# A change to a kernel

A Trainium2 kernel in raw Bass. Each change is traced through the code before it is run; then its result is given, and at the end why.

## The inputs

From the reference program:

~~~python
kernel_name = 'mk_seq_postln_d1_jaxref_r8_452bc5'
~~~

The reference program's inputs, by name, type and shape:

~~~text
L0_attn_x: float32 [4, 1024, 128]
L0_attn_delta: float32 [128, 2, 1]
L0_attn_alpha: float32 [128, 2, 1]
L0_attn_beta: float32 [128, 2, 1]
L0_attn_gamma: float32 [128, 2]
L0_attn_omega: float32 [128]
L0_ffn_router_w: float32 [8, 128]
L0_ffn_router_b: float32 [8]
L0_ffn_w1: float32 [8, 512, 128]
L0_ffn_b1: float32 [8, 512]
L0_ffn_w2: float32 [8, 128, 512]
L0_ffn_b2: float32 [8, 128]
L0_ffn_ln_w: float32 [128]
L0_ffn_ln_b: float32 [128]
~~~

## The kernel

This version passes the check below. Parts that the changes do not touch are left out, as marked.

~~~python
import math
from contextlib import ExitStack
import concourse.bass as bass
from concourse import mybir
f32 = mybir.dt.float32
f32r = mybir.dt.float32r
bf16 = mybir.dt.bfloat16
i32 = mybir.dt.int32
ALU = mybir.AluOpType
ACT = mybir.ActivationFunctionType
AX = mybir.AxisListType
P = 128
BATCH, SEQ, D = 4, 1024, 128
T = BATCH * SEQ
E, FF, TOP = 8, 512, 2
FC = FF // P
CH = 2 * P
NCH = T // CH
NT = T // P
CB = SEQ // CH
SCALE = math.sqrt(0.5)
LN_EPS, FFN_EPS = 1e-5, 1e-12
BIG = 3.0e38
GROUPS = [4, 8, 14, 6]
G = len(GROUPS)
T0 = [sum(GROUPS[:g]) for g in range(G + 1)]
SLOTS = [TOP * m + E - 1 for m in GROUPS]
N0 = [sum(SLOTS[:g]) for g in range(G + 1)]
NS = N0[G]
PAIRS = NS // 2
assert T0[G] == NT and NS % 2 == 0 and all(m % 2 == 0 for m in GROUPS)
SCHEDULE = [
    ("A", 0, 2), ("R", 0), ("A", 2, 2),
    ("AC", 0, 2, 4), ("RC", 1, 2), ("AC", 4, 7, 6), ("RC", 2, 11), ("AC", 13, 3, 13), ("RC", 3, 16),
    ("C", 18, 6), ("DC", 24, 6, 0), ("C", 30, 9), ("DC", 39, 7, 6),
    ("D", 13),
]
POOL = [("a", 0), ("a", 1), ("S", 0, 0, 4), ("a", 2), ("S", 0, 4, 4), ("a", 3), ("a", 4), ("a", 5)]
POOL += [("S", 1, 0, 4), ("a", 6), ("S", 1, 4, 6), ("a", 7), ("S", 1, 10, 6)] + [("a", a) for a in range(8, 13)]
POOL += [("S", 2, 0, 6), ("a", 13), ("S", 2, 6, 6), ("a", 14), ("S", 2, 12, 6), ("a", 15), ("S", 2, 18, 10)]
POOL += [("g", 0), ("g", 1), ("S", 3, 0, 12), ("n", 0), ("n", 1), ("g", 2), ("p", 0), ("n", 2)]
for _d in range(3, 6):
    POOL += [("g", _d), ("p", _d - 2), ("n", _d)]
POOL += [("p", 4), ("p", 5), ("g", 6), ("g", 7), ("n", 6), ("n", 7)]
for _d in range(6, 11):
    POOL += [("p", _d), ("g", _d + 2), ("n", _d + 2)]
POOL += [("p", 11), ("p", 12), ("g", 13), ("n", 13), ("g", 14), ("n", 14), ("p", 13), ("g", 15), ("n", 15)]
POOL += [("p", 14), ("p", 15), ("p", 16)]
PREP_DVE = 12
def at_least(eng, sem, value):
    if not (isinstance(value, int) and value <= 0):
        eng.wait_ge(sem, value)
def repeat(eng, lo, hi, body):
    if hi - lo <= 1:
        for i in range(lo, hi):
            body(i)
    else:
        with eng.Fori(lo, hi) as i:
            body(i)
def segment(eng, n, body, last_apart=False, first=1):
    for i in range(first):
        body(i)
    hi = n - 1 if last_apart and n > 1 else n
    repeat(eng, first, hi, body)
    if hi < n:
        body(n - 1)
def ema_moe_kernel(nc, xT, prm, rows, rwT, w1T, w2T, b1, b2, out):
    xs_dram = nc.dram_tensor("slots_in", [NS * P, D], f32).ap()
    y_dram = nc.dram_tensor("slots_out", [NS * P, D], f32).ap()
    bias_dram = nc.dram_tensor("bias_parts", [3, E * FF + E * D], bf16).ap()
    ctx = ExitStack()
    with ctx:
        def sb(name, shape, dt=f32):
            return ctx.enter_context(nc.sbuf_tensor(name, shape, dt))
        def sem(name):
            return ctx.enter_context(nc.semaphore(name))
        x_sb = sb("x_sb", [P, T])
        x2 = sb("x2", [P, NT, D])
        w1h, w1l = sb("w1h", [P, E * FF], f32r), sb("w1l", [P, E * FF], f32r)
        w2 = sb("w2", [P, E * FF])
        yg = sb("yg", [P, NCH, 2 * TOP, D])
        stage = yg[:, :, :, :].rearrange("p a b c -> p (a b c)")
        bias = sb("bias", [P, 2, E, FF], bf16)
        b1_rows, b2_rows = (bias[:, k].rearrange("p e f -> p (e f)") for k in range(2))
        bcol = sb("bcol", [P, 40])
        bpart = sb("bpart", [P, 3, 40], bf16)
# ... lines 87 to 90 left out
        zeros = sb("zeros", [P, 8 * D])
        ident, centre = sb("ident", [P, P]), sb("centre", [P, P])
        ones, before = sb("ones", [P, P], bf16), sb("before", [P, P], bf16)
# ... lines 94 to 100 left out
        M = max(GROUPS)
# ... lines 102 to 111 left out
        slotf = sb("slotf", [P, TOP, M])
        slots = sb("slots", [P, TOP, NT], i32)
# ... lines 114 to 117 left out
        JM = max(SLOTS)
        jidx, ecmp, esum = sb("jidx", [1, JM]), sb("ecmp", [1, JM, E]), sb("esum", [1, JM])
        eid = sb("eid", [1, PAIRS + 1, 4], i32)
# ... lines 121 to 129 left out
        def pb(name):
            return ctx.enter_context(nc.psum_tensor(name, [P, 512], f32))
# ... lines 132 to 135 left out
        pace = sb("pace", [P, 1])
        stok = bank_a[:, 0:CH]
        raw = bank_a[:, CH:CH + 2 * E]
        prm_in, row_in, rw_in, b_in = sem("prm_in"), sem("row_in"), sem("rw_in"), sem("b_in")
        x_in = [sem(f"x_in{k}") for k in range(4)]
        w_in = [sem(f"w_in{k}") for k in range(4)]
        bias_out, bias_back, cleared = sem("bias_out"), sem("bias_back"), sem("cleared")
        const = sem("const")
        pa_tanh = sem("pa_tanh")
        prep = sem("prep")
        rwc_ps = sem("rwc_ps")
        whigh, wlow = sem("whigh"), sem("wlow")
        h1_ready, h2_ready, carry_ready = sem("h1_ready"), sem("h2_ready"), sem("carry_ready")
        t1_ready, t2_ready, v_ready, th_ready = sem("t1_ready"), sem("t2_ready"), sem("v_ready"), sem("th_ready")
        p_ready, s_ready, stok_ready = sem("p_ready"), sem("s_ready"), sem("stok_ready")
        st_ready, mv_ready, ve_ready, rs_ready = sem("st_ready"), sem("mv_ready"), sem("ve_ready"), sem("rs_ready")
        x2_ready = sem("x2_ready")
        route = sem("route")
        both_ready, counted, rd_ready, rth_ready = sem("both_ready"), sem("counted"), sem("rd_ready"), sem("rth_ready")
        slots_ready = sem("slots_ready")
        scattered = [sem(f"scattered{k}") for k in range(G)]
        xs_in, xsT_ready, xh_ready, xl_ready = sem("xs_in"), sem("xsT_ready"), sem("xh_ready"), sem("xl_ready")
        z_ready, g_ready, gT_ready = sem("z_ready"), sem("g_ready"), sem("gT_ready")
        gt_ready, y_ready, y_moved = sem("gt_ready"), sem("y_ready"), sem("y_moved")
        y_out = sem("y_out")
        gathering = [sem(f"gathering{k}") for k in range(2)]
# ... lines 162 to 168 left out
        def _(sp):
            sp.dma_start(prm_sb[:], prm).then_inc(prm_in, 16)
            XP = T // 4
            sp.dma_start(x_sb[:, 0:XP], xT[:, 0:XP]).then_inc(x_in[0], 16)
            sp.dma_start(rw_sb[:], rwT).then_inc(rw_in, 16)
            sp.dma_start(row_sb[:], rows.to_broadcast([P, E + 2 * D])).then_inc(row_in, 16)
            sp.dma_start(bcol[:, 0:32], b1).then_inc(b_in, 16)
            sp.dma_start(bcol[:, 32:40], b2).then_inc(b_in, 16)
            sp.wait_ge(const, 1)
            for n in range(0, NS, 8):
                k = min(8, NS - n)
                sp.dma_start(xs_dram[n * P:(n + k) * P, :].rearrange("(p r) d -> p (r d)", p=P),
                             zeros[:, 0:k * D]).then_inc(cleared, 16)
                if n == 8:
                    sp.dma_start(x_sb[:, XP:2 * XP], xT[:, XP:2 * XP]).then_inc(x_in[1], 16)
                    for k in range(4):
                        cols = slice(k * 2048, (k + 1) * 2048)
                        if k < 2:
                            sp.dma_start(stage[:, cols], w1T[:, cols]).then_inc(w_in[k], 16)
                        else:
                            cols = slice((k - 2) * 2048, (k - 1) * 2048)
                            sp.dma_start(w2[:, cols], w2T[:, cols]).then_inc(w_in[k], 16)
                    for k in range(2, 4):
                        sp.dma_start(x_sb[:, k * XP:(k + 1) * XP], xT[:, k * XP:(k + 1) * XP]).then_inc(x_in[k], 16)
                    sp.wait_ge(prep, PREP_DVE)
                    for r in range(3):
                        sp.dma_start(bias_dram[r, 0:E * FF].rearrange("(p c) -> p c", p=P),
                                     bpart[:, r, 0:32]).then_inc(bias_out, 16)
                        sp.dma_start(bias_dram[r, E * FF:].rearrange("(p c) -> p c", p=P),
                                     bpart[:, r, 32:40]).then_inc(bias_out, 16)
                    sp.wait_ge(bias_out, 6 * 16)
                    sp.wait_ge(const, 3)
                    sp.dma_start(b1_rows[0:3, :], bias_dram[:, 0:E * FF]).then_inc(bias_back, 16)
                    sp.dma_start(bias[0:3, 1, :, 0:D], bias_dram[:, E * FF:].rearrange("r (e d) -> r e d", e=E))\
                        .then_inc(bias_back, 16)
            def load(b):
                at_least(sp, xsT_ready, b)
                sp.dma_start(xs[:], xs_dram[bass.ds(b * 2 * P, 2 * P), :].rearrange("(k p) d -> p k d", p=P))\
                    .then_inc(xs_in, 16)
            def store_y(b):
                sp.wait_ge(y_moved, 2 * b + 2)
                sp.dma_start(y_dram[bass.ds(b * 2 * P, 2 * P), :].rearrange("(k p) d -> p k d", p=P), y_sb[:])\
                    .then_inc(y_out, 16)
            def store_o(d):
                sp.wait_ge(o_ready, d + 1)
                sp.dma_start(out[bass.ds(d * CH, CH), :].rearrange("(k p) d -> p k d", p=P), o_sb[:])\
                    .then_inc(o_out, 16)
            def group_wait(b):
                for k in range(G):
                    if N0[k] // 2 == b:
                        sp.wait_ge(scattered[k], 16 * TOP * GROUPS[k])
            first_of = [N0[k] // 2 for k in range(G)]
            def pairs(b0, n, d0=None):
                at = b0
                while at < b0 + n:
# ... lines 224 to 226 left out
                    while end < b0 + n and end + 2 not in first_of and (end + 2 < PAIRS) == (at + 2 < PAIRS) \
                            and at >= 1 and (d0 != 0 or at >= b0 + 2):
                        end += 1
                    def body(b, at=at):
                        if at + 2 < PAIRS:
                            load(b + 2)
                        if at >= 1:
                            store_y(b - 1)
                        if d0 is not None and not (d0 == 0 and at < b0 + 2):
                            store_o(b - b0 + d0 - 2)
# ... lines 237 to 241 left out
            for seg in SCHEDULE:
# ... lines 243 to 251 left out
                elif seg[0] == "D":
                    repeat(sp, seg[1] - 2, NCH, store_o)
            sp.wait_ge(o_out, 16 * NCH)
        @block.gpsimd
        def _(pool):
            pool.memset(zeros[:], 0.0).then_inc(const, 1)
            pool.memset(b1_rows, 0.0).then_inc(const, 1)
            pool.memset(bias[:, 1, :, 0:D], 0.0).then_inc(const, 1)
            pool.memset(ident[:], 0.0).then_inc(const, 1)
            pool.memset(ones[:], 1.0).then_inc(const, 1)
            pool.wait_ge(const, 5)
            pool.affine_select(out=ident[:], in_=ident[:], compare_op=ALU.not_equal, fill=1.0, base=0,
                               pattern=[[-1, P]], channel_multiplier=1).then_inc(const, 1)
            pool.affine_select(out=before[:], in_=ones[:], compare_op=ALU.is_gt, fill=0.0, base=0,
                               pattern=[[1, P]], channel_multiplier=-1).then_inc(const, 1)
            pool.memset(power[:], -0.5).then_inc(const, 1)
            imprecise = dict(channel_multiplier=0, allow_small_or_imprecise_dtypes=True)
            pool.iota(rev[:], pattern=[[-1, E]], base=E, **imprecise).then_inc(const, 1)
            pool.iota(k128[:], pattern=[[P, M]], base=0, **imprecise).then_inc(const, 1)
            pool.iota(jidx[:], pattern=[[1, JM]], base=0, **imprecise).then_inc(const, 1)
            def scatter(gr, k0, n):
                if k0 == 0:
                    pool.wait_ge(slots_ready, gr + 1)
                    if gr == 0:
                        pool.wait_ge(cleared, 16 * -(-NS // 8))
                for k in range(k0, k0 + n):
                    t, top = T0[gr] + k // TOP, k % TOP
                    pool.indirect_dma_start(
                        out=xs_dram, out_offset=bass.IndirectOffsetOnAxis(ap=slots[:, top, t:t + 1], axis=0),
                        in_=x2[:, t, :], in_offset=None, bounds_check=NS * P - 1, oob_is_err=False,
                    ).then_inc(scattered[gr], 16)
            def gather(d):
                written = next(N0[gr + 1] * P for gr in range(G) if 2 * d < T0[gr + 1])
                for gr in range(G):
                    if 2 * d == T0[gr]:
                        pool.wait_ge(y_out, 16 * ((N0[gr + 1] - 1) // 2 + 1))
                if d >= 2:
                    pool.wait_ge(gathering[d % 2], 64 * (d // 2))
                for k in range(2):
                    for top in range(TOP):
                        pool.indirect_dma_start(
                            out=yg[:, d, 2 * k + top, :], out_offset=None, in_=y_dram[0:written, :],
                            in_offset=bass.IndirectOffsetOnAxis(ap=slots[:, top, 2 * d + k:2 * d + k + 1], axis=0),
                            bounds_check=written - 1, oob_is_err=False,
                        ).then_inc(gathering[d % 2], 16)
            for item in POOL:
                kind, d = item[0], item[1]
                if kind == "a":
                    pool.wait_ge(ve_ready, d + 1)
                    pool.tensor_tensor(rs_a[:], ve_a[:], power[:, 0:2], ALU.pow).then_inc(rs_ready, 1)
                elif kind == "S":
                    scatter(*item[1:])
                elif kind == "g":
                    gather(d)
                elif kind == "n":
                    pool.wait_ge(gathering[d % 2], 64 * (d // 2 + 1))
                    pool.engine_nop().then_inc(gathered, 1)
                else:
                    pool.wait_ge(dvar_ready, d + 1)
                    pool.tensor_tensor(rs_d[:], ve_d[:], power[:], ALU.pow).then_inc(drs_ready, 1)
        @block.scalar
        def _(act):
            act.wait_ge(prm_in, 16)
            act.activation(pa[:], prm_sb[:, 0:4], ACT.Tanh, scale=0.5).then_inc(pa_tanh, 1)
            def split_high():
                for k in range(2):
                    cols = slice(k * 2048, (k + 1) * 2048)
                    act.wait_ge(w_in[k], 16)
                    act.activation(w1h[:, cols], stage[:, cols], ACT.Copy).then_inc(whigh, 1)
            def scale_h1(a):
                act.wait_ge(h1_ready, a + 1)
                if isinstance(a, int) and a == 0:
                    act.wait_ge(prep, 6)
                else:
                    act.wait_ge(t2_ready, a)
                act.activation(t1[:], h[:, 0, :], ACT.Copy, scale=cf[:, 0:1]).then_inc(t1_ready, 1)
            def tanh_v(a):
                act.wait_ge(v_ready, a + 1)
                at_least(act, p_ready, a)
                act.activation(th[:], v[:], ACT.Tanh).then_inc(th_ready, 1)
            def high_x(b):
                act.wait_ge(xsT_ready, b + 1)
                act.activation(xh[:], bank_x[:, 0:2 * P], ACT.Copy).then_inc(xh_ready, 1)
            def gelu(n, k):
                act.wait_ge(z_ready, n + 1)
                act.activation(g[k][:], bank_z[k][:], ACT.Gelu).then_inc(g_ready, 1)
            def move_g(n, k):
                act.wait_ge(gT_ready, n + 1)
                act.activation(gt[k][:], bank_g[k][:], ACT.Copy).then_inc(gt_ready, 1)
            def move_y(n, k, first=False):
                act.wait_ge(y_ready, n + 1)
                if k == 0 and not first:
                    act.wait_ge(y_out, 8 * n)
                act.activation(y_sb[:, k, :], bank_y[k][:, 0:D], ACT.Copy).then_inc(y_moved, 1)
            def pair(b, a=None):
                first, last = isinstance(b, int) and b == 0, isinstance(b, int) and b == PAIRS - 1
                if a is not None:
                    scale_h1(a)
                gelu(2 * b, 0)
                if not first:
                    move_g(2 * b - 1, 1)
                if a is not None:
                    tanh_v(a)
                if not last:
                    high_x(b + 1)
                gelu(2 * b + 1, 1)
                move_g(2 * b, 0)
                if not first:
                    move_y(2 * b - 2, 0, first=isinstance(b, int) and b == 1)
                    move_y(2 * b - 1, 1)
            groups_routed = 0
            for seg in SCHEDULE:
                kind = seg[0]
                if kind == "A":
                    repeat(act, seg[1], seg[1] + 1, lambda a: (scale_h1(a), tanh_v(a)))
                    repeat(act, seg[1] + 1, seg[1] + seg[2], lambda a: (scale_h1(a), tanh_v(a)))
                elif kind in ("R", "RC"):
                    gr = seg[1]
                    if kind == "RC":
                        pair(seg[2])
                        pair(seg[2] + 1)
                    act.wait_ge(rd_ready, gr + 1)
                    act.activation(rth[:, 0:GROUPS[gr]], rd[:, 0:GROUPS[gr]], ACT.Tanh, scale=0.5)\
                        .then_inc(rth_ready, 1)
                    if gr == 0:
                        split_high()
                elif kind == "AC":
                    _, b0, n, a0 = seg
                    if b0 == 0:
                        high_x(0)
                    segment(act, n, lambda i, b0=b0, a0=a0: pair(b0 + i, a0 + i), first=2 if b0 == 0 else 1)
                elif kind == "C":
                    segment(act, seg[2], lambda i, b0=seg[1]: pair(b0 + i), seg[1] + seg[2] == PAIRS)
                elif kind == "DC":
                    _, b0, n, d0 = seg
                    segment(act, n, lambda i, b0=b0: pair(b0 + i), b0 + n == PAIRS)
                    if b0 + n == PAIRS:
# ... lines 389 to 392 left out
        def _(pe):
            pe.wait_ge(prep, 7)
            pe.wait_ge(rw_in, 16)
            pe.matmul(bank_a[:, 0:E], centre[:], rw_sb[:], start=True, stop=True).then_inc(rwc_ps, 1)
            pe.wait_ge(prep, 8)
            def turn_s(a):
                pe.wait_ge(s_ready, a + 1)
                at_least(pe, x2_ready, a)
                for k in range(2):
                    pe.transpose(stok[:, k * P:(k + 1) * P], s[:, k * P:(k + 1) * P], ident[:])
                for k in range(2):
                    last = pe.matmul(raw[:, k * E:(k + 1) * E], s[:, k * P:(k + 1) * P], rwc[:], start=True, stop=True)
                last.then_inc(stok_ready, 1)
            def turn_x(b):
                pe.wait_ge(xs_in, 16 * (b + 1))
                at_least(pe, xl_ready, b)
                for k in range(2):
                    last = pe.transpose(bank_x[:, k * P:(k + 1) * P], xs[:, k, :], ident[:])
                last.then_inc(xsT_ready, 1)
            def experts(b):
                _, values = nc.values_load_multi_w_load_instructions(
                    eid[0:1, bass.ds(b, 1), :], engines=[mybir.EngineType.PE], min_val=0, max_val=(E - 1) * FF,
                    skip_runtime_bounds_check_because="counts of experts, kept to E - 1 by a minimum on the chip")
                return values
            def up(b, k, e):
                cols = bass.ds(e, FF)
                if k == 0:
                    pe.wait_ge(xl_ready, b + 1)
                at_least(pe, g_ready, 2 * b + k - 1)
                xhk, xlk = xh[:, k * P:(k + 1) * P], xl[:, k * P:(k + 1) * P]
                zb = bank_z[k][:]
                pe.matmul(zb, xhk, w1h[:, cols], start=True, stop=False)
                pe.matmul(zb, xhk, w1l[:, cols], start=False, stop=False)
                pe.matmul(zb, xlk, w1h[:, cols], start=False, stop=False)
                pe.matmul(zb, ones[:], b1_rows[:, cols], start=False, stop=True).then_inc(z_ready, 1)
            def turn_g(n, k):
                pe.wait_ge(g_ready, n + 1)
                at_least(pe, gt_ready, n - 1)
                for c in range(FC):
                    last = pe.transpose(bank_g[k][:, c * P:(c + 1) * P], g[k][:, c * P:(c + 1) * P], ident[:])
                last.then_inc(gT_ready, 1)
            def down(n, k, e):
                pe.wait_ge(gt_ready, n + 1)
                at_least(pe, y_moved, n - 1)
                yb = bank_y[k][:, 0:D]
                for c in range(FC):
                    pe.matmul(yb, gt[k][:, c * P:(c + 1) * P], w2[:, bass.ds(e + c * P, P)],
                              start=(c == 0), stop=False)
                pe.matmul(yb, ones[:], b2_rows[:, bass.ds(e, D)], start=False, stop=True)\
                    .then_inc(y_ready, 1)
            def pair(b, a=None):
                first, last = isinstance(b, int) and b == 0, isinstance(b, int) and b == PAIRS - 1
                before0, before1, own0, own1 = experts(b)
                up(b, 0, own0)
                if not first:
                    turn_g(2 * b - 1, 1)
                    down(2 * b - 2, 0, before0)
                up(b, 1, own1)
                if not last:
                    turn_x(b + 1)
                turn_g(2 * b, 0)
                if not first:
                    down(2 * b - 1, 1, before1)
                if a is not None:
                    turn_s(a)
            for seg in SCHEDULE:
# ... lines 459 to 461 left out
                elif kind in ("R", "RC"):
                    gr = seg[1]
                    m = GROUPS[gr]
                    if kind == "RC":
                        pair(seg[2])
                    pe.wait_ge(both_ready, gr + 1)
                    pe.wait_ge(x2_ready, T0[gr + 1] // 2)
                    mm = both[:].rearrange("p t e -> p (t e)")[:, 0:m * E]
                    pe.matmul(bank_a[:, 0:m * E], before[:], mm, start=True, stop=True)
                    pe.matmul(bank_a[:, P:P + m * E], ones[:], mm, start=True, stop=True).then_inc(counted, 1)
                    if kind == "RC":
                        pair(seg[2] + 1)
                    pe.wait_ge(slots_ready, gr + 1)
                elif kind == "AC":
                    _, b0, n, a0 = seg
                    if b0 == 0:
                        turn_x(0)
                        pe.wait_ge(wlow, 2)
                        for k in range(2, 4):
                            pe.wait_ge(w_in[k], 16)
                        pe.wait_ge(bias_back, 32)
                    segment(pe, n, lambda i, b0=b0, a0=a0: pair(b0 + i, a0 + i), first=2 if b0 == 0 else 1)
                elif kind == "C":
                    segment(pe, seg[2], lambda i, b0=seg[1]: pair(b0 + i), seg[1] + seg[2] == PAIRS)
# ... lines 486 to 494 left out
        def _(dve):
            steps = [0]
            def prepared(ins):
                ins.then_inc(prep, 1)
                steps[0] += 1
            dve.memset(carry[:], 0.0).then_inc(carry_ready, 1)
            dve.memset(keep[:], 1.0).then_inc(route, 1)
            dve.memset(ve_d[:], 1.0).then_inc(route, 1)
            dve.memset(eid[:], 0).then_inc(route, 1)
            for m in restart:
                dve.memset(restart[m][:], 1.0).then_inc(route, 1)
            ROUTE0 = 3 + len(restart)
            dve.wait_ge(route, ROUTE0)
            dve.memset(keep[:, 0:NCH + 1:CB], 0.0).then_inc(route, 1)
            for m in restart:
                dve.memset(restart[m][:, 0:E * m:m], 0.0).then_inc(route, 1)
            ROUTE0 += 1 + len(restart)
            rc = [ROUTE0]
            def link(ins):
                rc[0] += 1
                ins.then_inc(route, 1)
                dve.wait_ge(route, rc[0])
            dve.wait_ge(pa_tanh, 1)
            prepared(dve.tensor_scalar(pa[:], pa[:], 0.5, 0.5, ALU.mult, ALU.add))
            dve.wait_ge(prep, 1)
            prepared(dve.tensor_tensor(q[:], pa[:, 0:2], pa[:, 2:4], ALU.mult))
            prepared(dve.tensor_tensor(cf[:], pa[:, 0:2], prm_sb[:, 4:6], ALU.mult))
            dve.wait_ge(prep, 3)
            prepared(dve.tensor_scalar(q[:], q[:], -1.0, 1.0, ALU.mult, ALU.add))
            prepared(dve.tensor_scalar(om[:], prm_sb[:, 8:9], 0.5, None, ALU.mult))
            prepared(dve.scalar_tensor_tensor(cf[:], cf[:], 0.5 * SCALE, prm_sb[:, 6:8], ALU.mult, ALU.mult))
            dve.wait_ge(const, 11)
            prepared(dve.tensor_scalar(centre[:], ident[:], -1.0 / D, None, ALU.add))
            dve.wait_ge(rwc_ps, 1)
            prepared(dve.tensor_copy(rwc[:], bank_a[:, 0:E]))
            dve.wait_ge(b_in, 32)
            prepared(dve.tensor_copy(bpart[:, 0, :], bcol[:]))
            dve.wait_ge(prep, 9)
            prepared(dve.tensor_tensor(bcol[:], bcol[:], bpart[:, 0, :], ALU.subtract))
            dve.wait_ge(prep, 10)
            prepared(dve.tensor_copy(bpart[:, 1, :], bcol[:]))
            dve.wait_ge(prep, 11)
            prepared(dve.tensor_tensor(bpart[:, 2, :], bcol[:], bpart[:, 1, :], ALU.subtract))
            dve.wait_ge(prep, PREP_DVE)
            assert steps[0] == PREP_DVE
            def mix_1(a):
                xc = x_sb[:, bass.ds(a * CH, CH)]
                dve.wait_ge(carry_ready, a + 1)
                for n, ready in ((0, h1_ready), (1, h2_ready)):
                    dve.tensor_tensor_scan(h[:, n, :], q[:, n:n + 1].to_broadcast([P, CH]), xc,
                                           carry[:, n:n + 1], ALU.mult, ALU.add).then_inc(ready, 1)
                dve.wait_ge(h2_ready, a + 1)
                dve.tensor_tensor(carry[:], h[:, :, CH - 1], keep[:, bass.ds(a + 1, 1)].to_broadcast([P, 2]),
                                  ALU.mult).then_inc(carry_ready, 1)
                dve.wait_ge(t1_ready, a + 1)
                dve.scalar_tensor_tensor(t2[:], h[:, 1, :], cf[:, 1:2], t1[:], ALU.mult, ALU.add)\
                    .then_inc(t2_ready, 1)
                dve.wait_ge(t2_ready, a + 1)
                dve.scalar_tensor_tensor(v[:], xc, om[:, 0:1], t2[:], ALU.mult, ALU.add).then_inc(v_ready, 1)
            def mix_2(a):
                xc = x_sb[:, bass.ds(a * CH, CH)]
                dve.wait_ge(th_ready, a + 1)
                dve.scalar_tensor_tensor(p[:], th[:], 1.0, v[:], ALU.add, ALU.mult).then_inc(p_ready, 1)
                dve.wait_ge(p_ready, a + 1)
                dve.tensor_tensor(s[:], p[:], xc, ALU.add).then_inc(s_ready, 1)
            def mix_3(a):
                dve.wait_ge(stok_ready, a + 1)
                for k in range(2):
                    last = dve.bn_stats(st_a[:, k, :], stok[:, k * P:(k + 1) * P])
                last.then_inc(st_ready, 1)
                dve.wait_ge(st_ready, a + 1)
                dve.memset(pace[:], 0.0)
                for k in range(2):
                    last = dve.bn_aggr(mv_a[:, k, :], st_a[:, k, :])
                last.then_inc(mv_ready, 1)
                dve.wait_ge(mv_ready, a + 1)
                dve.tensor_scalar(ve_a[:], mv_a[:, :, 1], LN_EPS, None, ALU.add).then_inc(ve_ready, 1)
            def mix_4(a):
                dve.wait_ge(rs_ready, a + 1)
                for k in range(2):
                    dve.tensor_scalar(logit[:, bass.ds(2 * a + k, 1), :].rearrange("p a e -> p (a e)"),
                                      raw[:, k * E:(k + 1) * E], rs_a[:, k:k + 1], None, ALU.mult)
                for k in range(2):
                    last = dve.tensor_scalar(x2[:, bass.ds(2 * a + k, 1), :].rearrange("p a e -> p (a e)"),
                                             stok[:, k * P:(k + 1) * P], mv_a[:, k, 0:1], rs_a[:, k:k + 1],
                                             ALU.subtract, ALU.mult)
                last.then_inc(x2_ready, 1)
            def route_group(gr, beside=None):
# ... lines 583 to 587 left out
                def over_e(x):
                    return x[:, 0:m].rearrange("p (t a) -> p t a", a=1).to_broadcast(full)
                def first_max(src, mx, o):
                    link(dve.tensor_reduce(mx[:, 0:m], src, AX.X, ALU.max))
                    link(dve.tensor_tensor(wk, src, over_e(mx), ALU.is_equal))
                    link(dve.tensor_tensor(wk, wk, revb, ALU.mult))
                    link(dve.tensor_reduce(rkm[:, 0:m], wk, AX.X, ALU.max))
                    link(dve.tensor_tensor(o, wk, over_e(rkm), ALU.is_equal))
                if gr == 0:
                    dve.wait_ge(row_in, 16)
                dve.wait_ge(x2_ready, (t0 + m) // 2)
                link(dve.tensor_tensor(lg, lg, rb.rearrange("p (a e) -> p a e", a=1).to_broadcast(full), ALU.add))
                first_max(lg, rm[0], o1)
                link(dve.tensor_scalar(wa, o1, -BIG, 0.5 * BIG, ALU.mult, ALU.add))
                link(dve.tensor_tensor(wa, wa, lg, ALU.min))
                first_max(wa, rm[1], o2)
                dve.tensor_tensor(rd[:, 0:m], rm[0][:, 0:m], rm[1][:, 0:m], ALU.subtract).then_inc(rd_ready, 1)
                dve.tensor_tensor(both[:, 0:m, :], o1, o2, ALU.add).then_inc(both_ready, 1)
                if beside is not None:
                    low_x(beside + 1)
                dve.wait_ge(counted, gr + 1)
                pos = bank_a[:, 0:m * E].rearrange("p (t e) -> p t e", e=E)
                totp = bank_a[:, P:P + m * E].rearrange("p (t e) -> p e t", e=E)
# ... lines 611 to 625 left out
                                       .to_broadcast([P, E, m]), ALU.add))
                link(dve.tensor_tensor(spos[:, 0:m, :], pos, inc3.rearrange("p e t -> p t e"), ALU.add))
                for k, o in enumerate((o1, o2)):
                    link(dve.tensor_tensor(wk, o, spos[:, 0:m, :], ALU.mult))
                    link(dve.tensor_reduce(slotf[:, k, 0:m], wk, AX.X, ALU.add))
                J = SLOTS[gr]
                link(dve.tensor_tensor(ecmp[0:1, 0:J, :],
                                       ends[0:1, :].rearrange("p (a e) -> p a e", a=1).to_broadcast([1, J, E]),
                                       jidx[0:1, 0:J].rearrange("p (j a) -> p j a", a=1).to_broadcast([1, J, E]),
                                       ALU.is_le))
                link(dve.tensor_reduce(esum[0:1, 0:J], ecmp[0:1, 0:J, :], AX.X, ALU.add))
                for n0 in (N0[gr], N0[gr] + 1):
                    j0, b, k = n0 - N0[gr], n0 // 2, n0 % 2
                    cnt = (J - j0 + 1) // 2
                    for row, col in ((b, 2 + k), (b + 1, k)):
                        dve.tensor_scalar(eid[0:1, row:row + cnt, col], esum[0:1, j0:J:2], float(E - 1), float(FF),
                                          ALU.min, ALU.mult)
                dve.tensor_copy(slots[:, :, t0:t0 + m], slotf[:, :, 0:m]).then_inc(slots_ready, 1)
                if beside is not None:
                    low_x(beside + 2)
                dve.wait_ge(rth_ready, gr + 1)
                dve.tensor_scalar(wts[:, 0, t0:t0 + m], rth[:, 0:m], 0.5, 0.5, ALU.mult, ALU.add)
                link(dve.tensor_scalar(wts[:, 1, t0:t0 + m], rth[:, 0:m], -0.5, 0.5, ALU.mult, ALU.add))
            ones_e = restart[min(restart)][:, 1:2].to_broadcast([P, E])
            def split_low():
                for k in range(2):
                    cols = slice(k * 2048, (k + 1) * 2048)
                    dve.wait_ge(whigh, k + 1)
                    dve.tensor_tensor(w1l[:, cols], stage[:, cols], w1h[:, cols].bitcast(f32), ALU.subtract)\
                        .then_inc(wlow, 1)
            def low_x(b):
                dve.wait_ge(xh_ready, b + 1)
                dve.tensor_tensor(xl[:], bank_x[:, 0:2 * P], xh[:].bitcast(f32), ALU.subtract).then_inc(xl_ready, 1)
            def close(j):
                apart = isinstance(j, int)
                has_o = not (apart and j < 2)
# ... lines 662 to 721 left out
                if has_z:
# ... lines 723 to 725 left out
                    last.then_inc(zn_ready, 1)
            def pair(b, before=None, behind=None):
                if before:
                    before()
                if not (isinstance(b, int) and b == PAIRS - 1):
                    low_x(b + 1)
                if behind:
                    behind()
            for seg in SCHEDULE:
                kind = seg[0]
                if kind in ("A", "AC"):
                    a0 = seg[-1] if kind == "AC" else seg[1]
                    n = seg[2]
                    for k in range(4):
                        if a0 * CH <= k * SEQ < (a0 + n) * CH or (a0 * CH // SEQ == k):
                            dve.wait_ge(x_in[k], 16)
                    if kind == "AC" and seg[1] == 0:
                        low_x(0)
                    def body(i, kind=kind, a0=a0, b0=seg[1]):
                        begins = isinstance(i, int) and i == 0
                        a = a0 + i
                        def before_s():
                            if not begins:
                                mix_4(a - 1)
                            mix_2(a)
                        mix_1(a)
                        before_s()
                        if kind == "AC":
                            pair(b0 + i)
                        mix_3(a)
                    segment(dve, n, body)
                    mix_4(a0 + n - 1)
                elif kind == "R":
                    route_group(seg[1])
                    if seg[1] == 0:
                        split_low()
                elif kind == "RC":
                    route_group(seg[1], beside=seg[2])
                elif kind == "C":
                    segment(dve, seg[2], lambda i, b0=seg[1]: pair(b0 + i), seg[1] + seg[2] == PAIRS)
                elif kind == "DC":
                    _, b0, n, d0 = seg
# ... lines 768 to 773 left out
_INS = ["xT", "prm", "rows", "rwT", "w1T", "w2T", "b1", "b2"]
def kernel(**inputs):
# ... lines 776 to 792 left out
    for name in _INS:
        a = np.ascontiguousarray(laid[name])
        arrays[f"in_{name}"] = a
        args.append(nc.dram_tensor(f"in_{name}", a.shape, mybir.dt.from_np(a.dtype), kind="ExternalInput").ap())
    args.append(nc.dram_tensor("out_0", (T, D), f32, kind="ExternalOutput").ap())
# ... lines 798 to 801 left out
~~~

## The check

Each version is built for the chip and then run in the instruction-level simulator with its race detector on. The run must end, and the outputs must be finite and agree with the reference within bounds. A version can fail by a data race, a semaphore race, a deadlock, NaN or inf, wrong values, a read of memory that it has not written, or a refusal by the build. The simulator fills memory that was never written with NaN and refuses most reads of bytes that still belong to an earlier tile.

## Change 1, to the kernel above

~~~diff
--- before.py
+++ after.py
@@ -35,7 +35,7 @@
     ("C", 18, 6), ("DC", 24, 6, 0), ("C", 30, 9), ("DC", 39, 7, 6),
     ("D", 13),
 ]
-POOL = [("a", 0), ("a", 1), ("S", 0, 0, 4), ("a", 2), ("S", 0, 4, 4), ("a", 3), ("a", 4), ("a", 5)]
+POOL = [("a", 0), ("w", 0), ("w", 1), ("a", 1), ("w", 2), ("w", 3), ("S", 0, 0, 4), ("a", 2), ("S", 0, 4, 4), ("a", 3), ("a", 4), ("a", 5)]
 POOL += [("S", 1, 0, 4), ("a", 6), ("S", 1, 4, 6), ("a", 7), ("S", 1, 10, 6)] + [("a", a) for a in range(8, 13)]
 POOL += [("S", 2, 0, 6), ("a", 13), ("S", 2, 6, 6), ("a", 14), ("S", 2, 12, 6), ("a", 15), ("S", 2, 18, 10)]
 POOL += [("g", 0), ("g", 1), ("S", 3, 0, 12), ("n", 0), ("n", 1), ("g", 2), ("p", 0), ("n", 2)]
@@ -47,6 +47,7 @@
 POOL += [("p", 11), ("p", 12), ("g", 13), ("n", 13), ("g", 14), ("n", 14), ("p", 13), ("g", 15), ("n", 15)]
 POOL += [("p", 14), ("p", 15), ("p", 16)]
 PREP_DVE = 12
+CONST = 11
 def at_least(eng, sem, value):
     if not (isinstance(value, int) and value <= 0):
         eng.wait_ge(sem, value)
@@ -139,7 +140,8 @@
         prm_in, row_in, rw_in, b_in = sem("prm_in"), sem("row_in"), sem("rw_in"), sem("b_in")
         x_in = [sem(f"x_in{k}") for k in range(4)]
         w_in = [sem(f"w_in{k}") for k in range(4)]
-        bias_out, bias_back, cleared = sem("bias_out"), sem("bias_back"), sem("cleared")
+        bias_out, bias_back = sem("bias_out"), sem("bias_back")
+        cleared = [sem(f"cleared{k}") for k in range(G)]
         const = sem("const")
         pa_tanh = sem("pa_tanh")
         prep = sem("prep")
@@ -152,7 +154,7 @@
         x2_ready = sem("x2_ready")
         route = sem("route")
         both_ready, counted, rd_ready, rth_ready = sem("both_ready"), sem("counted"), sem("rd_ready"), sem("rth_ready")
-        slots_ready = sem("slots_ready")
+        slots_ready, experts_ready = sem("slots_ready"), sem("experts_ready")
         scattered = [sem(f"scattered{k}") for k in range(G)]
         xs_in, xsT_ready, xh_ready, xl_ready = sem("xs_in"), sem("xsT_ready"), sem("xh_ready"), sem("xl_ready")
         z_ready, g_ready, gT_ready = sem("z_ready"), sem("g_ready"), sem("gT_ready")
@@ -174,33 +176,35 @@
             sp.dma_start(row_sb[:], rows.to_broadcast([P, E + 2 * D])).then_inc(row_in, 16)
             sp.dma_start(bcol[:, 0:32], b1).then_inc(b_in, 16)
             sp.dma_start(bcol[:, 32:40], b2).then_inc(b_in, 16)
+            def clear(gr):
+                for n in range(N0[gr], N0[gr + 1], 8):
+                    k = min(8, N0[gr + 1] - n)
+                    sp.dma_start(xs_dram[n * P:(n + k) * P, :].rearrange("(p r) d -> p (r d)", p=P),
+                                 zeros[:, 0:k * D]).then_inc(cleared[gr], 16)
             sp.wait_ge(const, 1)
-            for n in range(0, NS, 8):
-                k = min(8, NS - n)
-                sp.dma_start(xs_dram[n * P:(n + k) * P, :].rearrange("(p r) d -> p (r d)", p=P),
-                             zeros[:, 0:k * D]).then_inc(cleared, 16)
-                if n == 8:
-                    sp.dma_start(x_sb[:, XP:2 * XP], xT[:, XP:2 * XP]).then_inc(x_in[1], 16)
-                    for k in range(4):
-                        cols = slice(k * 2048, (k + 1) * 2048)
-                        if k < 2:
-                            sp.dma_start(stage[:, cols], w1T[:, cols]).then_inc(w_in[k], 16)
-                        else:
-                            cols = slice((k - 2) * 2048, (k - 1) * 2048)
-                            sp.dma_start(w2[:, cols], w2T[:, cols]).then_inc(w_in[k], 16)
-                    for k in range(2, 4):
-                        sp.dma_start(x_sb[:, k * XP:(k + 1) * XP], xT[:, k * XP:(k + 1) * XP]).then_inc(x_in[k], 16)
-                    sp.wait_ge(prep, PREP_DVE)
-                    for r in range(3):
-                        sp.dma_start(bias_dram[r, 0:E * FF].rearrange("(p c) -> p c", p=P),
-                                     bpart[:, r, 0:32]).then_inc(bias_out, 16)
-                        sp.dma_start(bias_dram[r, E * FF:].rearrange("(p c) -> p c", p=P),
-                                     bpart[:, r, 32:40]).then_inc(bias_out, 16)
-                    sp.wait_ge(bias_out, 6 * 16)
-                    sp.wait_ge(const, 3)
-                    sp.dma_start(b1_rows[0:3, :], bias_dram[:, 0:E * FF]).then_inc(bias_back, 16)
-                    sp.dma_start(bias[0:3, 1, :, 0:D], bias_dram[:, E * FF:].rearrange("r (e d) -> r e d", e=E))\
-                        .then_inc(bias_back, 16)
+            clear(0)
+            for k in range(2):
+                cols = slice(k * 2048, (k + 1) * 2048)
+                sp.dma_start(stage[:, cols], w1T[:, cols]).then_inc(w_in[k], 16)
+            sp.dma_start(x_sb[:, XP:2 * XP], xT[:, XP:2 * XP]).then_inc(x_in[1], 16)
+            sp.wait_ge(prep, PREP_DVE)
+            for r in range(3):
+                sp.dma_start(bias_dram[r, 0:E * FF].rearrange("(p c) -> p c", p=P),
+                             bpart[:, r, 0:32]).then_inc(bias_out, 16)
+                sp.dma_start(bias_dram[r, E * FF:].rearrange("(p c) -> p c", p=P),
+                             bpart[:, r, 32:40]).then_inc(bias_out, 16)
+            for k in range(2):
+                cols = slice(k * 2048, (k + 1) * 2048)
+                sp.dma_start(w2[:, cols], w2T[:, cols]).then_inc(w_in[2 + k], 16)
+            sp.wait_ge(bias_out, 6 * 16)
+            sp.wait_ge(const, CONST)
+            sp.dma_start(b1_rows[0:3, :], bias_dram[:, 0:E * FF]).then_inc(bias_back, 16)
+            sp.dma_start(bias[0:3, 1, :, 0:D], bias_dram[:, E * FF:].rearrange("r (e d) -> r e d", e=E))\
+                .then_inc(bias_back, 16)
+            for k in range(2, 4):
+                sp.dma_start(x_sb[:, k * XP:(k + 1) * XP], xT[:, k * XP:(k + 1) * XP]).then_inc(x_in[k], 16)
+            for gr in range(1, G):
+                clear(gr)
             def load(b):
                 at_least(sp, xsT_ready, b)
                 sp.dma_start(xs[:], xs_dram[bass.ds(b * 2 * P, 2 * P), :].rearrange("(k p) d -> p k d", p=P))\
@@ -255,11 +259,9 @@
         @block.gpsimd
         def _(pool):
             pool.memset(zeros[:], 0.0).then_inc(const, 1)
-            pool.memset(b1_rows, 0.0).then_inc(const, 1)
-            pool.memset(bias[:, 1, :, 0:D], 0.0).then_inc(const, 1)
             pool.memset(ident[:], 0.0).then_inc(const, 1)
             pool.memset(ones[:], 1.0).then_inc(const, 1)
-            pool.wait_ge(const, 5)
+            pool.wait_ge(const, 3)
             pool.affine_select(out=ident[:], in_=ident[:], compare_op=ALU.not_equal, fill=1.0, base=0,
                                pattern=[[-1, P]], channel_multiplier=1).then_inc(const, 1)
             pool.affine_select(out=before[:], in_=ones[:], compare_op=ALU.is_gt, fill=0.0, base=0,
@@ -269,11 +271,12 @@
             pool.iota(rev[:], pattern=[[-1, E]], base=E, **imprecise).then_inc(const, 1)
             pool.iota(k128[:], pattern=[[P, M]], base=0, **imprecise).then_inc(const, 1)
             pool.iota(jidx[:], pattern=[[1, JM]], base=0, **imprecise).then_inc(const, 1)
+            pool.memset(b1_rows, 0.0).then_inc(const, 1)
+            pool.memset(bias[:, 1, :, 0:D], 0.0).then_inc(const, 1)
             def scatter(gr, k0, n):
                 if k0 == 0:
                     pool.wait_ge(slots_ready, gr + 1)
-                    if gr == 0:
-                        pool.wait_ge(cleared, 16 * -(-NS // 8))
+                    pool.wait_ge(cleared[gr], 16 * -(-SLOTS[gr] // 8))
                 for k in range(k0, k0 + n):
                     t, top = T0[gr] + k // TOP, k % TOP
                     pool.indirect_dma_start(
@@ -294,8 +297,16 @@
                             in_offset=bass.IndirectOffsetOnAxis(ap=slots[:, top, 2 * d + k:2 * d + k + 1], axis=0),
                             bounds_check=written - 1, oob_is_err=False,
                         ).then_inc(gathering[d % 2], 16)
+            def split_low(k):
+                cols = slice(k * 1024, (k + 1) * 1024)
+                pool.wait_ge(whigh, k // 2 + 1)
+                pool.tensor_tensor(w1l[:, cols], stage[:, cols], w1h[:, cols].bitcast(f32), ALU.subtract)\
+                    .then_inc(wlow, 1)
             for item in POOL:
                 kind, d = item[0], item[1]
+                if kind == "w":
+                    split_low(d)
+                    continue
                 if kind == "a":
                     pool.wait_ge(ve_ready, d + 1)
                     pool.tensor_tensor(rs_a[:], ve_a[:], power[:, 0:2], ALU.pow).then_inc(rs_ready, 1)
@@ -345,6 +356,8 @@
                 act.activation(y_sb[:, k, :], bank_y[k][:, 0:D], ACT.Copy).then_inc(y_moved, 1)
             def pair(b, a=None):
                 first, last = isinstance(b, int) and b == 0, isinstance(b, int) and b == PAIRS - 1
+                if isinstance(a, int) and a == NCH:
+                    a = None
                 if a is not None:
                     scale_h1(a)
                 gelu(2 * b, 0)
@@ -363,23 +376,26 @@
             for seg in SCHEDULE:
                 kind = seg[0]
                 if kind == "A":
-                    repeat(act, seg[1], seg[1] + 1, lambda a: (scale_h1(a), tanh_v(a)))
-                    repeat(act, seg[1] + 1, seg[1] + seg[2], lambda a: (scale_h1(a), tanh_v(a)))
+                    if seg[1] == 0:
+                        scale_h1(0)
+                        tanh_v(0)
+                    repeat(act, seg[1] + 1, seg[1] + seg[2] + 1, lambda a: (scale_h1(a), tanh_v(a)))
                 elif kind in ("R", "RC"):
                     gr = seg[1]
                     if kind == "RC":
                         pair(seg[2])
                         pair(seg[2] + 1)
+                    if gr == 0:
+                        split_high()
                     act.wait_ge(rd_ready, gr + 1)
                     act.activation(rth[:, 0:GROUPS[gr]], rd[:, 0:GROUPS[gr]], ACT.Tanh, scale=0.5)\
                         .then_inc(rth_ready, 1)
-                    if gr == 0:
-                        split_high()
                 elif kind == "AC":
                     _, b0, n, a0 = seg
                     if b0 == 0:
                         high_x(0)
-                    segment(act, n, lambda i, b0=b0, a0=a0: pair(b0 + i, a0 + i), first=2 if b0 == 0 else 1)
+                    segment(act, n, lambda i, b0=b0, a0=a0: pair(b0 + i, a0 + i + 1), a0 + n == NCH,
+                            first=2 if b0 == 0 else 1)
                 elif kind == "C":
                     segment(act, seg[2], lambda i, b0=seg[1]: pair(b0 + i), seg[1] + seg[2] == PAIRS)
                 elif kind == "DC":
@@ -471,12 +487,12 @@
                     pe.matmul(bank_a[:, P:P + m * E], ones[:], mm, start=True, stop=True).then_inc(counted, 1)
                     if kind == "RC":
                         pair(seg[2] + 1)
-                    pe.wait_ge(slots_ready, gr + 1)
+                    pe.wait_ge(experts_ready, gr + 1)
                 elif kind == "AC":
                     _, b0, n, a0 = seg
                     if b0 == 0:
                         turn_x(0)
-                        pe.wait_ge(wlow, 2)
+                        pe.wait_ge(wlow, 4)
                         for k in range(2, 4):
                             pe.wait_ge(w_in[k], 16)
                         pe.wait_ge(bias_back, 32)
@@ -523,7 +539,7 @@
             prepared(dve.tensor_scalar(q[:], q[:], -1.0, 1.0, ALU.mult, ALU.add))
             prepared(dve.tensor_scalar(om[:], prm_sb[:, 8:9], 0.5, None, ALU.mult))
             prepared(dve.scalar_tensor_tensor(cf[:], cf[:], 0.5 * SCALE, prm_sb[:, 6:8], ALU.mult, ALU.mult))
-            dve.wait_ge(const, 11)
+            dve.wait_ge(const, 9)
             prepared(dve.tensor_scalar(centre[:], ident[:], -1.0 / D, None, ALU.add))
             dve.wait_ge(rwc_ps, 1)
             prepared(dve.tensor_copy(rwc[:], bank_a[:, 0:E]))
@@ -629,6 +645,7 @@
                     link(dve.tensor_tensor(wk, o, spos[:, 0:m, :], ALU.mult))
                     link(dve.tensor_reduce(slotf[:, k, 0:m], wk, AX.X, ALU.add))
                 J = SLOTS[gr]
+                dve.tensor_copy(slots[:, :, t0:t0 + m], slotf[:, :, 0:m]).then_inc(slots_ready, 1)
                 link(dve.tensor_tensor(ecmp[0:1, 0:J, :],
                                        ends[0:1, :].rearrange("p (a e) -> p a e", a=1).to_broadcast([1, J, E]),
                                        jidx[0:1, 0:J].rearrange("p (j a) -> p j a", a=1).to_broadcast([1, J, E]),
@@ -638,21 +655,15 @@
                     j0, b, k = n0 - N0[gr], n0 // 2, n0 % 2
                     cnt = (J - j0 + 1) // 2
                     for row, col in ((b, 2 + k), (b + 1, k)):
-                        dve.tensor_scalar(eid[0:1, row:row + cnt, col], esum[0:1, j0:J:2], float(E - 1), float(FF),
-                                          ALU.min, ALU.mult)
-                dve.tensor_copy(slots[:, :, t0:t0 + m], slotf[:, :, 0:m]).then_inc(slots_ready, 1)
+                        last = dve.tensor_scalar(eid[0:1, row:row + cnt, col], esum[0:1, j0:J:2], float(E - 1),
+                                                 float(FF), ALU.min, ALU.mult)
+                last.then_inc(experts_ready, 1)
                 if beside is not None:
                     low_x(beside + 2)
                 dve.wait_ge(rth_ready, gr + 1)
                 dve.tensor_scalar(wts[:, 0, t0:t0 + m], rth[:, 0:m], 0.5, 0.5, ALU.mult, ALU.add)
                 link(dve.tensor_scalar(wts[:, 1, t0:t0 + m], rth[:, 0:m], -0.5, 0.5, ALU.mult, ALU.add))
             ones_e = restart[min(restart)][:, 1:2].to_broadcast([P, E])
-            def split_low():
-                for k in range(2):
-                    cols = slice(k * 2048, (k + 1) * 2048)
-                    dve.wait_ge(whigh, k + 1)
-                    dve.tensor_tensor(w1l[:, cols], stage[:, cols], w1h[:, cols].bitcast(f32), ALU.subtract)\
-                        .then_inc(wlow, 1)
             def low_x(b):
                 dve.wait_ge(xh_ready, b + 1)
                 dve.tensor_tensor(xl[:], bank_x[:, 0:2 * P], xh[:].bitcast(f32), ALU.subtract).then_inc(xl_ready, 1)
@@ -737,28 +748,26 @@
                     a0 = seg[-1] if kind == "AC" else seg[1]
                     n = seg[2]
                     for k in range(4):
-                        if a0 * CH <= k * SEQ < (a0 + n) * CH or (a0 * CH // SEQ == k):
+                        if k * SEQ // CH in range(a0 + (a0 > 0), a0 + n + 1):
                             dve.wait_ge(x_in[k], 16)
                     if kind == "AC" and seg[1] == 0:
                         low_x(0)
                     def body(i, kind=kind, a0=a0, b0=seg[1]):
-                        begins = isinstance(i, int) and i == 0
                         a = a0 + i
-                        def before_s():
-                            if not begins:
-                                mix_4(a - 1)
-                            mix_2(a)
-                        mix_1(a)
-                        before_s()
+                        mix_2(a)
+                        if not (isinstance(i, int) and i == 0):
+                            mix_4(a - 1)
+                        if not (isinstance(a, int) and a == NCH - 1):
+                            mix_1(a + 1)
                         if kind == "AC":
                             pair(b0 + i)
                         mix_3(a)
-                    segment(dve, n, body)
+                    if a0 == 0:
+                        mix_1(0)
+                    segment(dve, n, body, a0 + n == NCH)
                     mix_4(a0 + n - 1)
                 elif kind == "R":
                     route_group(seg[1])
-                    if seg[1] == 0:
-                        split_low()
                 elif kind == "RC":
                     route_group(seg[1], beside=seg[2])
                 elif kind == "C":
~~~

### Trace

1. The diff in order.
 - `POOL`: adds `("w", 0..3)` among `a0`, `a1` and `S 0`. `CONST = 11` is new.
 - Semaphores: `cleared` becomes four; `experts_ready` is new.
 - SP: clears `xs_dram` group by group; reorders the `stage`, `x_sb`, `w2` and bias DMAs; waits `const` at 11 before the bias read-back.
 - GpSimd: the `b1_rows` and `bias` memsets move to the end of the constants; its own wait is 3; `scatter` waits `cleared[gr]`; `split_low(k)` moves here from the Vector engine in 1024-column parts.
 - ACT: `scale_h1` and `tanh_v` run one chunk ahead; `split_high` precedes the `rd_ready` wait.
 - PE: waits `experts_ready` for `slots_ready`, and `wlow` 4 for 2.
 - DVE: `const` 9; `slots` copied before `eid`; `x_in` waits recomputed; body order is `mix_2(a)`, `mix_4(a-1)`, `mix_1(a+1)`, `pair`, `mix_3(a)`.

2. Constant counts. GpSimd increments in order: zeros 1, ident 2, ones 3, the two selects 4 and 5, power 6, rev 7, k128 8, jidx 9, b1_rows 10, bias 11. Its wait of 3 covers `ident` and `ones`. DVE's 9 covers every constant it reads in the printed lines, `jidx` included. PE reads `ident`, `before` and `ones` after `prep` 7 and 8, which follow that wait. SP's 11 covers both memsets before the DMAs write rows 0:3 over them, and PE reads the biases after `bias_back` 32. Each count belongs to one producer engine, so no foreign increment can meet a wait.

3. Clearing. `SLOTS` = 15, 23, 35, 19; `N0` = 0, 15, 38, 73, 92. `clear(0)` issues n=0 (k=8) and n=8 (k=7): two DMAs, 32. The groups give 2, 3, 5 and 3 DMAs, and `16 * -(-SLOTS[gr] // 8)` asks 32, 48, 80 and 48. Every wait is the full total, the only value the Trainium skill's DMA page says means all data landed. Rows cover 0..91 with no gap.

4. Can `clear(1)` overtake a scatter or trail a load? Group 1 scatters wait `cleared[1]`. Pair 7 takes slots 14 and 15, across the boundary; `group_wait(7)` waits `scattered[1]`, which follows `cleared[1]`. Clears of groups 1 to 3 may run beside group 0's scatter, whose `out=xs_dram` names the whole tensor. The rows differ if group 0 slots stay below 15*128; the base addition is in the left-out part of `route_group`. The earlier kernel already lets group 1 scatters run beside loads of group 0 rows with the same operand form, so overlap is judged by rows actually touched.

5. SP blocking. Before the x loads SP waits `prep` 12, `bias_out` 96 and `const` 11. `prep` needs `b_in`, `prm_in` and, for PE, `rw_in`, all issued earlier. None of these waits needs `x_in[1..3]`, so SP proceeds. `w_in[0..1]` precede the `prep` wait.

6. Does GpSimd's `w0` before `a1` close a cycle? `w0` waits `whigh` 1, after ACT's chunks 0, 1 and 2. ACT `tanh_v(2)` needs `v_ready` 3, from `mix_1(2)` in DVE body(1). That body runs `mix_2(1)`, `mix_4(0)` (needs `a0`, already before `w0`), `mix_1(2)`, `mix_3(1)`; only then does `mix_4(1)` wait for `a1`. ACT reaches `split_high`, whose waits are only `w_in[0]`, `w_in[1]`. Then `w0,w1,a1` run. `S 0` waits `slots_ready` 1, after `mix_4(1)`. No cycle.

7. `split_low` on GpSimd. Columns k*1024, four parts, 4096 in all; `k // 2 + 1` gives 1,1,2,2 against 2048-column highs. All operands are SBUF, so GpSimd's PSUM ban is not touched. PE's `wlow` 4 is the full count. `stage` is `yg`, overwritten by gathers issued from GpSimd: is the read finished? `gather(0)` waits `y_out` for group 0, which descends from `y_ready`, from PE after `wlow` 4. Removing the split from DVE therefore loses no order.

8. ACT and DVE trip counts. ACT: 0; then 1,2; then 3,4; AC gives 5,6; 7..13; 14,15,16. For the last, `a0 + n == NCH` (13+3=16) makes the final trip a Python int, so `a == NCH` turns to None. DVE `mix_1`: 0 outside, then a+1 = 1..15, with 16 skipped by the int a=15. Sixteen each, in matching segments.

9. Reuse with the look-ahead. `mix_1(a+1)` writes `h` after `t1_ready` a+1 was waited in `mix_1(a)`. It writes `v` after `mix_2(a)` waited `th_ready` a+1, so ACT finished reading it. ACT writes `th` for a+1 under `p_ready` a+1. `t1` is guarded by `t2_ready`. `s`: `mix_2(a)` follows `mix_3(a-1)`, which waited `stok_ready` a, set by PE's last read of `s`. `ve_a` is rewritten in `mix_3(a)` after `mix_4(a-1)` in the same body, and that waited `rs_ready`. PE's `turn_s(a)` needs `x2_ready` a, issued by DVE before `mix_3(a)` blocks. At a segment's first trip the previous `mix_4(a0+n-1)` has run.

10. Middle trip of AC with b=5, a=7: DVE `mix_1(8)` needs `t1_ready` 9; ACT issues `scale_h1(8)` first in its pair(5). ACT `tanh_v(8)` needs `p_ready` 8, from `mix_2(7)`, earlier on DVE. PE `turn_s(7)` ends its pair; its gelu inputs come from ACT before any wait on DVE's `mix_3(7)`. No loop.

11. Input waits. `k*4 in range(a0 + (a0 > 0), a0 + n + 1)`: A 0: k=0; A 2: range(3,5), k=1 for chunk 4; AC 4: none, chunks 5,6 already in; AC 6: range(7,14), k=2 and 3; AC 13: none. Each precedes `mix_1` of chunks 4, 8, 12.

12. Routing order. `slotf` is linked before the `slots` copy, which itself increments `slots_ready`. `esum` is linked before the four `eid` writes; PE's load of `eid` now waits their last. PE's next `bank_a` write stays behind DVE's reads of `pos` and `totp`, since `experts_ready` is later still. `x2` was waited before routing, so scatters read finished rows. One thing is not visible: whether a `route_group` scratch tile aliases `v` or `th`, now live across routing; the declarations are left out.

13. Weighing: no step leaves a fault. The riskiest new access is scatter of group 0 beside `clear(1)` to `clear(3)`, closed by `cleared[gr]` together with disjoint rows. Next is the gather over `stage`, closed by the `y_out` wait. The forecast is a pass, with residual doubt on unseen declarations.

Verdict before the run: it passes the check (chance of passing: 86 in 100).

### Result

The version passed the check.

## Why change 1 passed

A near version deadlocked:

~~~text
DeadlockException: Deadlock detected!
simulate(): machine quiescent with 17 timeline(s) still parked — deadlock:
  core 0 I-1054: parked on SemWait { wait: SyncWait { sync_type: semaphore, id: 142, ant_name: Some("rd_ready"), wait_mode: sem_ge_imm, wait_value: Some(1), wait_reg: None }, receive_overhead_ns: 8 }
  core 0 I-1582: parked on SemWait { wait: SyncWait { sync_type: semaphore, id: 140, ant_name: Some("both_ready"), wait_mode: sem_ge_imm, wait_value: Some(1), wait_reg: None }, receive_overhead_ns: 12 }
[cut]
~~~

From that version to this one:

~~~diff
--- before.py
+++ after.py
@@ -386,9 +386,9 @@
                         pair(seg[2])
                         pair(seg[2] + 1)
+                    if gr == 0:
+                        split_high()
                     act.wait_ge(rd_ready, gr + 1)
                     act.activation(rth[:, 0:GROUPS[gr]], rd[:, 0:GROUPS[gr]], ACT.Tanh, scale=0.5)\
                         .then_inc(rth_ready, 1)
-                    if gr == 0:
-                        split_high()
                 elif kind == "AC":
                     _, b0, n, a0 = seg
~~~

The place most likely to break is `("w", 0)` placed before `("a", 1)` in `POOL`. GpSimd takes items in order, so `a1` waits behind `pool.wait_ge(whigh, k // 2 + 1)`, and `whigh` comes only from ACT's `split_high()`.

In the passing version ACT runs `split_high()` before `act.wait_ge(rd_ready, gr + 1)`. ACT gets there after `tanh_v(2)`, whose `v_ready` 3 comes from `mix_1(2)` in DVE's `body(1)`, ahead of `mix_4(1)`, the first DVE wait on `a1`. `split_high` itself waits only for `w_in[0]` and `w_in[1]`.

The near version put `split_high()` after that wait, which closes a ring: `whigh` needs `rd_ready` 1; that needs `route_group(0)`, which waits `x2_ready` 2; that needs `mix_4(1)`, which waits `rs_ready` 2; that needs `a1`, parked behind `w0` on `whigh` 1. The message shows `rd_ready` at 1 (likely ACT) and `both_ready` at 1 (likely PE in `R 0`). The cut part would hold the GpSimd and DVE waits.

The original kernel also had `split_high()` after the `rd_ready` wait. There `split_low()` ran on DVE after `route_group`, and GpSimd never waited for `whigh`. The deciding rule, in-order waiting per engine, comes from the code's order, and the message fits it.

On a chip. No chip run of this version is shown, and a pass in the simulator leaves that open.

The trace in hindsight. The forecast was right. Step 6 decided it: it walked `w0`, `whigh`, `split_high`, `mix_4(1)` and `a1`, and found that ACT reaches `split_high` with only `w_in` waits left. That is the ring the near version closed. Step 5 misstates one thing: the `x_in[1]` load is issued before the `prep` wait, and only the `x_in[2]` and `x_in[3]` loads come after the three waits; its conclusion still holds. Step 13 ranked scatter beside `clear(1)` as riskiest; the neighbouring failure lay in step 6's place instead. The disjoint rows of step 4 and the aliasing doubt of step 12 rested on left-out lines; the pass settles both for the simulator.

To carry over. When work that waits for another engine is inserted into an in-order queue ahead of an item that engine indirectly needs, follow the awaited increment back through every earlier wait on its producer's queue, and check that none depends on the items now behind the new wait.
